# Second-layer attention epilogue spread over more pipeline steps on the vector and Pool engines, with FFN input transposes issued earlier

A Trainium2 kernel in raw Bass, reviewed for correctness before it was run.

## The reference

~~~python
import numpy as np
import jax
import jax.numpy as jnp
def _softmax(x, axis=-1):
    return jax.nn.softmax(x, axis=axis)
def _gelu(x):
    return jax.nn.gelu(x, approximate=True)
def _silu(x):
    return jax.nn.silu(x)
def _sigmoid(x):
    return jax.nn.sigmoid(x)
def _layernorm(x, axis=-1, eps=1e-05):
    m = jnp.mean(x, axis=axis, keepdims=True)
    v = jnp.var(x, axis=axis, keepdims=True)
    return (x - m) / jnp.sqrt(v + eps)
def _scatter_add(tgt, idx, src, axis=0):
    return tgt.at[idx].add(src)
def _segment_sum(src, seg, n):
    return jax.ops.segment_sum(src, seg, n)
kernel_name = 'mk_decoder_preln_d1_seqx_r4_7ad2b5'
def setup_inputs(seed: int=0):
    np.random.seed(seed)
    _w = jnp.asarray
    def _rec_inputs():
        import jax
        import jax.numpy as jnp
        _rk = jax.random.key(seed)
        x = 7.22e-05 + 1 * jax.random.normal(jax.random.fold_in(_rk, 1), (16, 128, 256), jnp.float32)
        _lenS = 128 - jax.random.randint(jax.random.fold_in(_rk, 7), (16,), 0, max(1, 128 // 4) + 1, jnp.int32)
        _lenS2 = 128 - jax.random.randint(jax.random.fold_in(_rk, 8), (16,), 0, max(1, 128 // 4) + 1, jnp.int32)
        _ctx_1024P = jax.random.normal(jax.random.fold_in(_rk, 11), (16, 16, 256), jnp.float32)
        _ctx_1024c = jax.random.dirichlet(jax.random.fold_in(_rk, 511), 0.3 * jnp.ones((16,), jnp.float32), (16, 128))
        _ctx_1024t = jnp.einsum('bsk,bkd->bsd', _ctx_1024c, _ctx_1024P)
        _ctx_1024t = _ctx_1024t * jax.lax.rsqrt(jnp.mean(jnp.square(_ctx_1024t)) + 1e-12) * 0.953939
        ctx_1024 = 4.13588e-05 + 0.999923 * (_ctx_1024t + 0.3 * jax.random.normal(jax.random.fold_in(_rk, 611), (16, 128, 256), jnp.float32))
        return (x, ctx_1024)
    x, ctx_1024 = _rec_inputs()
    def _L0_attn_setup():
        import jax, jax.numpy as jnp
        import numpy as np
        NUM_HEADS = 16
        WINDOW = 64
        LN_EPS = 1e-05
        key = jax.random.key(seed)
        k1, k2, k3 = jax.random.split(key, 3)
        B, L, D = (2, 512, 256)
        x = jax.random.normal(k1, (B, L, D), dtype=jnp.float32)
        w_qkv = jax.random.normal(k2, (3 * D, D), dtype=jnp.float32) * 0.02
        w_out = jax.random.normal(k3, (D, D), dtype=jnp.float32) * 0.02
        gamma = jnp.ones((D,), dtype=jnp.float32)
        beta = jnp.zeros((D,), dtype=jnp.float32)
        return {'x': x, 'w_qkv': w_qkv, 'w_out': w_out, 'gamma': gamma, 'beta': beta}
    _L0_attn_all = _L0_attn_setup()
    _L0_attn_in = {k: v for k, v in _L0_attn_all.items() if k in ('w_qkv', 'w_out', 'gamma', 'beta')}
    del _L0_attn_all
    def _L0_xattn_setup():
        import jax, jax.numpy as jnp
        import numpy as np
        D_MODEL = 256
        NUM_HEADS = 16
        HEAD_DIM = D_MODEL // NUM_HEADS
        B, S = (4, 512)
        key = jax.random.key(seed)
        ks = jax.random.split(key, 6)
        scale = 1.0 / np.sqrt(D_MODEL)
        return {'q': jax.random.normal(ks[0], (B, S, D_MODEL), dtype=jnp.float32), 'k': jax.random.normal(ks[1], (B, S, D_MODEL), dtype=jnp.float32), 'v': jax.random.normal(ks[2], (B, S, D_MODEL), dtype=jnp.float32), 'Wq': jax.random.normal(ks[3], (D_MODEL, D_MODEL), dtype=jnp.float32) * scale, 'Wk': jax.random.normal(ks[4], (D_MODEL, D_MODEL), dtype=jnp.float32) * scale, 'Wv': jax.random.normal(ks[5], (D_MODEL, D_MODEL), dtype=jnp.float32) * scale}
    _L0_xattn_all = _L0_xattn_setup()
    _L0_xattn_in = {k: v for k, v in _L0_xattn_all.items() if k in ('Wq', 'Wk', 'Wv')}
    del _L0_xattn_all
    def _L0_ffn_setup():
        import jax, jax.numpy as jnp
        import numpy as np
        BLOCK = 32
        W_BITS = 4
        ACT_BITS = 16
        def act_qdq(x):
            qmax = 2.0 ** (ACT_BITS - 1) - 1.0
            scale = jnp.maximum(jnp.max(jnp.abs(x)) / qmax, 1e-12)
            return jnp.clip(jnp.round(x / scale), -qmax - 1.0, qmax) * scale
        def fixed_qdq_u16(x):
            scale = 1.0 / 65536.0
            return jnp.clip(jnp.round(x / scale), 0.0, 65535.0) * scale
        def lpbq_dequant(w):
            O, I = w.shape
            qmax = 2.0 ** (W_BITS - 1) - 1.0
            wb = w.reshape(O, I // BLOCK, BLOCK)
            s = jnp.maximum(jnp.max(jnp.abs(wb), axis=-1, keepdims=True) / qmax, 1e-12)
            wq = jnp.clip(jnp.round(wb / s), -qmax - 1.0, qmax) * s
            return wq.reshape(O, I)
        key = jax.random.key(seed)
        k1, k2, k3, k4 = jax.random.split(key, 4)
        B, S, H, I = (2, 1024, 256, 768)
        x = jax.random.normal(k1, (B, S, H), jnp.float32)
        w_gate = jax.random.normal(k2, (I, H), jnp.float32) * 0.02
        w_up = jax.random.normal(k3, (I, H), jnp.float32) * 0.02
        w_down = jax.random.normal(k4, (H, I), jnp.float32) * 0.02
        return {'x': x, 'w_gate': w_gate, 'w_up': w_up, 'w_down': w_down}
    _L0_ffn_all = _L0_ffn_setup()
    _L0_ffn_in = {k: v for k, v in _L0_ffn_all.items() if k in ('w_gate', 'w_up', 'w_down')}
    del _L0_ffn_all
    return {'x': x, 'ctx_1024': ctx_1024, 'L0_attn_w_qkv': _L0_attn_in['w_qkv'], 'L0_attn_w_out': _L0_attn_in['w_out'], 'L0_attn_gamma': _L0_attn_in['gamma'], 'L0_attn_beta': _L0_attn_in['beta'], 'L0_xattn_Wq': _L0_xattn_in['Wq'], 'L0_xattn_Wk': _L0_xattn_in['Wk'], 'L0_xattn_Wv': _L0_xattn_in['Wv'], 'L0_ffn_w_gate': _L0_ffn_in['w_gate'], 'L0_ffn_w_up': _L0_ffn_in['w_up'], 'L0_ffn_w_down': _L0_ffn_in['w_down']}
def reference(x, ctx_1024, L0_attn_w_qkv, L0_attn_w_out, L0_attn_gamma, L0_attn_beta, L0_xattn_Wq, L0_xattn_Wk, L0_xattn_Wv, L0_ffn_w_gate, L0_ffn_w_up, L0_ffn_w_down):
    import jax
    import jax.numpy as jnp
    def _L0_attn_ref(x, w_qkv, w_out, gamma, beta):
        import jax, jax.numpy as jnp
        import numpy as np
        NUM_HEADS = 16
        WINDOW = 64
        LN_EPS = 1e-05
        B, L, D = x.shape
        H = NUM_HEADS
        HD = D // H
        residual = x
        mu = jnp.mean(x, axis=-1, keepdims=True)
        var = jnp.mean(jnp.square(x - mu), axis=-1, keepdims=True)
        xn = (x - mu) * jax.lax.rsqrt(var + LN_EPS) * gamma + beta
        qkv = jnp.einsum('bld,ed->ble', xn, w_qkv).reshape(B, L, 3, H, HD)
        qkv = jnp.transpose(qkv, (2, 0, 3, 1, 4))
        q, k, v = (qkv[0], qkv[1], qkv[2])
        scores = jnp.einsum('bhqd,bhkd->bhqk', q, k) / jnp.sqrt(jnp.float32(HD))
        idx = jnp.arange(L)
        band = jnp.abs(idx[:, None] - idx[None, :]) <= WINDOW // 2
        scores = jnp.where(band[None, None], scores, -jnp.inf)
        attn = jax.nn.softmax(scores, axis=-1)
        out = jnp.einsum('bhqk,bhkd->bhqd', attn, v)
        out = jnp.transpose(out, (0, 2, 1, 3)).reshape(B, L, D)
        return residual + jnp.einsum('bld,ed->ble', out, w_out)
    def _L0_xattn_ref(q, k, v, Wq, Wk, Wv):
        import jax, jax.numpy as jnp
        import numpy as np
        D_MODEL = 256
        NUM_HEADS = 16
        HEAD_DIM = D_MODEL // NUM_HEADS
        B, S = (4, 512)
        b, s, d = q.shape
        qp = jnp.einsum('bsd,ed->bse', q, Wq)
        kp = jnp.einsum('bsd,ed->bse', k, Wk)
        vp = jnp.einsum('bsd,ed->bse', v, Wv)
        qh = qp.reshape(b, s, NUM_HEADS, HEAD_DIM).transpose(0, 2, 1, 3)
        kh = kp.reshape(b, s, NUM_HEADS, HEAD_DIM).transpose(0, 2, 1, 3)
        vh = vp.reshape(b, s, NUM_HEADS, HEAD_DIM).transpose(0, 2, 1, 3)
        scores = jnp.einsum('bhqd,bhkd->bhqk', qh, kh) / jnp.sqrt(jnp.float32(HEAD_DIM))
        attn = jax.nn.softmax(scores, axis=-1)
        att = jnp.einsum('bhqk,bhkd->bhqd', attn, vh)
        return att.reshape(b, s, d)
    def _L0_ffn_ref(x, w_gate, w_up, w_down):
        import jax, jax.numpy as jnp
        import numpy as np
        BLOCK = 32
        W_BITS = 4
        ACT_BITS = 16
        def act_qdq(x):
            qmax = 2.0 ** (ACT_BITS - 1) - 1.0
            scale = jnp.maximum(jnp.max(jnp.abs(x)) / qmax, 1e-12)
            return jnp.clip(jnp.round(x / scale), -qmax - 1.0, qmax) * scale
        def fixed_qdq_u16(x):
            scale = 1.0 / 65536.0
            return jnp.clip(jnp.round(x / scale), 0.0, 65535.0) * scale
        def lpbq_dequant(w):
            O, I = w.shape
            qmax = 2.0 ** (W_BITS - 1) - 1.0
            wb = w.reshape(O, I // BLOCK, BLOCK)
            s = jnp.maximum(jnp.max(jnp.abs(wb), axis=-1, keepdims=True) / qmax, 1e-12)
            wq = jnp.clip(jnp.round(wb / s), -qmax - 1.0, qmax) * s
            return wq.reshape(O, I)
        x = act_qdq(x)
        up = act_qdq(x @ lpbq_dequant(w_up).T)
        gate = act_qdq(x @ lpbq_dequant(w_gate).T)
        sig = fixed_qdq_u16(jax.nn.sigmoid(gate))
        gate = act_qdq(gate * sig)
        o = act_qdq(gate * up)
        return o @ lpbq_dequant(w_down).T
    x = x + _L0_attn_ref(_layernorm(x, axis=-1), L0_attn_w_qkv, L0_attn_w_out, L0_attn_gamma, L0_attn_beta)
    x = x + _L0_xattn_ref(_layernorm(x, axis=-1), ctx_1024, ctx_1024, L0_xattn_Wq, L0_xattn_Wk, L0_xattn_Wv)
    x = x + _L0_ffn_ref(_layernorm(x, axis=-1), L0_ffn_w_gate, L0_ffn_w_up, L0_ffn_w_down)
    return x
_drawn_inputs = setup_inputs
def setup_inputs(seed=0):
    import zlib
    import numpy as np
    out = dict(_drawn_inputs(seed))
    spreads = {'L0_attn_gamma': (1.0, 0.6), 'L0_attn_beta': (0.0, 0.8)}
    factors = {'L0_attn_w_qkv': 6.579,
     'L0_attn_w_out': 6.579,
     'L0_ffn_w_gate': 3.625,
     'L0_ffn_w_up': 3.336,
     'L0_ffn_w_down': 3.312}
    for name, (base, spread) in spreads.items():
        noise = np.random.default_rng([zlib.crc32(name.encode()), seed]).standard_normal(out[name].shape)
        drawn = base * np.exp(spread * noise) if base else spread * noise
        out[name] = jnp.asarray(drawn.astype(out[name].dtype))
    for name, factor in factors.items():
        out[name] = (out[name] * factor).astype(out[name].dtype)
    return out
~~~

## The kernel before

This version passed the check below.

Parts that the change does not touch are left out, as marked.

~~~python
from contextlib import ExitStack
import numpy as np
import concourse.bass as bass
from concourse import mybir
F32 = mybir.dt.float32
BF16 = mybir.dt.bfloat16
ALU = mybir.AluOpType
ACT = mybir.ActivationFunctionType
AX_X = mybir.AxisListType.X
P = 128
D = 256
KT = D // P
HEADS = 16
HD = D // HEADS
WINDOW = 64
LN_EPS = 1e-5
FF = 768
BLOCK = 32
QMAX = 32767.0
WQMAX = 7.0
SIG_LEVELS = 65536.0
SCALE_FLOOR = 1e-12
ROUND = 12582912.0
MASKED = -1e38
ONE_PAIR = float(np.array([0x3F803F80], np.uint32).view(np.float32)[0])
NB = 16
TOK = NB * P
CB = 4
NCH = NB // CB
CT = CB * P
HU = HEADS // 2
UPI = 8
ITERS = NB * 2 // UPI
SLOTS = UPI // 2
SPLIT = 3
COMBOS = [(0, 1), (0, 0), (0, 2), (1, 0), (1, 1), (2, 0)]
STACK = len(COMBOS) * HD
NEG = STACK
VW = HD + 1
FT = FF // P
HALF = TOK // 2
DVE_NORMS = 8
W_PIECES_GU = 2 * FT * D // FF
POOL_ROW = 3
UNIT_HEADS = [[[HU * half + i for i in range(HU)] for half in range(2)],
# ... lines 46 to 51 left out
def decoder_layer(nc, x, ctxT, wqkvT, woT, gamma, beta, xqT, xkT, xvT, w_gate, w_up, w_down, out):
    stacks = [[nc.dram_tensor(f"stack_{l}_{s}", [len(COMBOS), D, TOK], BF16, kind="Internal").ap()
# ... lines 54 to 56 left out
    with ExitStack() as ctx:
        def sb(name, shape, dt=F32):
            return ctx.enter_context(nc.sbuf_tensor(name, shape, dt))
        def sem(name):
            return ctx.enter_context(nc.semaphore(name))
# ... lines 62 to 126 left out
        bank = ctx.enter_context(nc.psum_tensor("bank", [P, 8, 512], F32))
# ... lines 128 to 154 left out
        L = [layer_semaphores(l) for l in range(2)]
# ... lines 156 to 226 left out
        PARTS_OF = [[0, 1, 2, 3], [2, 3, 0, 1]]
        @block.sync
        def _(sp):
            for c in range(NCH):
                sp.dma_start(resid[:, c * CB:(c + 1) * CB, :], x_v[:, c * CB:(c + 1) * CB, :]).then_inc(x_landed[c], 16)
                if c == 0:
                    sp.dma_start(w_qkv[:, :, :], wqkvT.rearrange("(k p) n -> p k n", p=P)).then_inc(w1_landed, 16)
# ... lines 234 to 249 left out
            def store_parts(l, c, which=range(4)):
                s = L[l]
                for pos in which:
# ... lines 253 to 255 left out
                    for part, ready in enumerate((s["hi_ready"], s["mid_ready"], s["lo_ready"])):
# ... lines 257 to 259 left out
                        sp.dma_start(dst.rearrange("c f k -> f c k"),
                                     parts[:, j, part:part + 1, :].to_broadcast([P, k, CT])).then_inc(s["stored"][j], 16)
            def stack_of(l, side, at):
                return stacks[l][side][:, :, at].rearrange("c (d h) k -> (c d) h k", h=HEADS)
# ... lines 264 to 270 left out
            def attention(l):
                s = L[l]
                def step(it, u, exists):
                    if exists(u + 2):
                        sp.wait_ge(s["mT_ready"], it * UPI + u + 3)
                        v = u + 2
                        sp.dma_start(q_stk[NEG:NEG + SPLIT, (v // 2) % SLOTS, HU * (v % 2):HU * (v % 2) + HU, :],
                                     m_T[:, v % 4, :]).then_inc(s["neg_landed"][v % 2], 16)
                    if u >= 0 and u % 2 == 1 and exists(u + UPI):
# ... lines 280 to 283 left out
                        sp.wait_ge(s["v_ready"], 2 * NCH)
                        sp.wait_ge(s["scoresT_done"], it * UPI + u + 1)
                        load_qk(l, b, u // 2)
                        sp.wait_ge(s["pv_done"], it * UPI + u + 1)
                        load_v(l, b, u // 2)
                    if isinstance(it, int) and it == 0:
# ... lines 290 to 295 left out
            for l in range(2):
# ... lines 297 to 304 left out
                if l == 1:
                    sp.wait_ge(L[0]["pv_done"], 2 * NB)
                for b in range(2):
                    load_qk(l, b, b)
                    load_v(l, b, b)
                attention(l)
            for c in range(NCH):
                sp.wait_ge(y_done, CB * (c + 1))
                sp.dma_start(out_v[:, c * CB:(c + 1) * CB, :], resid[:, c * CB:(c + 1) * CB, :]).then_inc(out_landed, 16)
            sp.wait_ge(out_landed, 16 * NCH)
        @block.gpsimd
        def _(pool):
# ... lines 317 to 328 left out
                    pool.wait_ge(band_half, 1)
            pool.wait_ge(consts, 5)
            def add_residual(c):
                pool.wait_ge(applied[0][c], CB)
                for b in range(c * CB, (c + 1) * CB):
                    pool.tensor_tensor(resid[:, b, :], resid[:, b, :], y[:, b, :], ALU.add).then_inc(ln_add, 1)
            def mid_parts(l, c):
                for pos, j in enumerate(PARTS_OF[l]):
                    n = 4 * c + pos
                    pool.wait_ge(L[l]["rest_ready"], n + 1)
                    if c:
                        pool.wait_ge(L[l]["stored"][j], 16 * SPLIT * c)
                    pool.tensor_scalar(parts[:, j, 1, :], rest[:, n % 2, :], 1.0, 0.0, ALU.mult, ALU.add)\
                        .then_inc(L[l]["mid_ready"], 1)
            def neg_parts(l):
                s = L[l]
                def step(it, u, exists):
                    if not exists(u + 3):
                        return
                    v = u + 3
                    n = it * UPI + v
                    m = negm[:, v % 4, :]
                    to = [mparts[:, v % 4, i * HU:(i + 1) * HU] for i in range(SPLIT)]
                    pool.wait_ge(s["max_done"], n + 1)
                    pool.tensor_tensor(to[0], m, zero[:, :], ALU.add).then_inc(s["mchain"], 1)
                    pool.wait_ge(s["mchain"], n * 3 + 1)
                    pool.tensor_tensor(mrest[:, :], m, to[0], ALU.subtract).then_inc(s["mchain"], 1)
                    pool.wait_ge(s["mchain"], n * 3 + 2)
                    pool.tensor_tensor(to[1], mrest[:, :], zero[:, :], ALU.add).then_inc(s["mchain"], 1)
                    pool.wait_ge(s["mchain"], n * 3 + 3)
                    pool.tensor_tensor(to[2], mrest[:, :], to[1], ALU.subtract).then_inc(s["mparts_ready"], 1)
                    pool.wait_ge(s["mparts_ready"], n + 1)
                def add(it, u, exists):
                    if l == 1 and u % 2 == 0 and exists(u - 1):
                        v = u - 2
                        nb = it * SLOTS + v // 2
                        pool.wait_ge(s["norm_done"], nb + 1)
                        r = resid[:, bass.ds(nb, 1), :].rearrange("p b w -> p (b w)")
                        pool.tensor_tensor(r, r, attn[:, v // 2 % 2, :], ALU.add).then_inc(s["resid_done"], 1)
                def both(it, u, exists):
                    step(it, u, exists)
                    add(it, u, exists)
                run_steps(pool, both, 3, 6)
            for kind, rnd, c in POOL_PLAN:
                if kind == "apply":
                    apply_norm(pool, rnd, c)
                elif kind == "add":
                    add_residual(c)
                else:
                    mid_parts(0, c)
            neg_parts(0)
            for c in range(NCH):
                mid_parts(1, c)
            neg_parts(1)
            def all_max(k):
                pool.wait_ge(red_in, k + 1)
                pool.partition_all_reduce(sc[:, 2 * k + 1:2 * k + 2], sc[:, 2 * k:2 * k + 1], P,
                                          bass.bass_isa.ReduceOp.max).then_inc(red_out, 1)
            def unround(v):
                return pool.tensor_scalar(v, v, 1.0, -ROUND, ALU.mult, ALU.add)
            pool.wait_ge(ln_coef, 2 * NCH + 2)
            for b in range(DVE_NORMS, NB):
                if b == DVE_NORMS + 2:
                    all_max(0)
                pool.tensor_scalar(y[:, b, :], resid[:, b, :], rstd[:, b:b + 1], nmr[:, b:b + 1], ALU.mult, ALU.add)\
                    .then_inc(pool_apply, 1)
            all_max(1)
            def gate_int(f):
                pool.wait_ge(g_round, f)
                unround(gate[:, f, :]).then_inc(g_int, 1)
            def sig_integer(f):
                v = sig[:, f % 2, :]
                pool.wait_ge(sig_done, f + 1)
                pool.tensor_scalar(v, v, SIG_LEVELS, ROUND, ALU.mult, ALU.add).then_inc(sig_round, 1)
                pool.wait_ge(sig_round, f)
                unround(v).then_inc(sig_int, 1)
# ... lines 405 to 413 left out
            for f in range(FT):
# ... lines 415 to 419 left out
                if f == POOL_ROW:
# ... lines 421 to 423 left out
                    pool.wait_ge(u_int, 1)
                    pool.tensor_tensor(up[:, f, :], up[:, f, :], gate[:, f, :], ALU.mult).then_inc(o_pool, 1)
            all_max(4)
        @block.scalar
        def _(act):
# ... lines 429 to 433 left out
            def evac_xT(l, c):
# ... lines 435 to 440 left out
                for k in range(KT):
# ... lines 442 to 444 left out
                    else:
                        act.activation(xT[:, c % 2, k, :], bank[:, k, :], ACT.Copy).then_inc(s["xT_ready"], 1)
            def hi_parts(l, c, which):
                s = L[l]
                for pos, j in enumerate(PARTS_OF[l]):
                    if pos in which:
                        n = 4 * c + pos
                        act.wait_ge(s["proj_done"], n + 1)
                        if c:
                            act.wait_ge(s["stored"][j], 16 * SPLIT * c)
                        act.activation(parts[:, j, 0, :], bank[:, 2 + j, :], ACT.Copy).then_inc(s["hi_ready"], 1)
            def evac_v(l, c):
                s = L[l]
# ... lines 458 to 463 left out
            def attention(l):
                s = L[l]
                def step(it, u, exists):
                    n = it * UPI + u
                    if u >= 0 and exists(u):
                        act.wait_ge(s["scoresT_done"], n + 1)
                        if exists(u - 2):
                            act.wait_ge(s["pv_done"], n - 1)
                        act.activation(probT[:, u % 2, :, :], ps_st, ACT.Exp, scale=HD ** -0.5)\
                            .then_inc(s["exp_done"], 1)
                    if l == 0 and exists(u - 1):
                        act.wait_ge(s["pv_done"], n)
                        if exists(u - 3):
                            act.wait_ge(s["oT_done"], n - 2)
                        act.activation(o_sb[:, (u - 1) % 2, :], ps_pv, ACT.Copy).then_inc(s["o_ready"], 1)
                    if exists(u + 2):
                        v = u + 2
                        act.wait_ge(s["mT_done"], n + 3)
                        act.activation(m_T[:, v % 4, :], ps_mt[0:SPLIT * HU, :], ACT.Copy).then_inc(s["mT_ready"], 1)
                    if l == 0 and u % 2 == 0 and exists(u - 4):
                        act.wait_ge(s["aT_done"], it * SLOTS + (u - 4) // 2 + 1)
                        act.activation(attnT[:, :, :], ps_ap[:, 0:D].rearrange("p (k t) -> p k t", k=KT), ACT.Copy)\
                            .then_inc(s["aT_ready"], 1)
# ... lines 487 to 503 left out
            for i in range(9):
# ... lines 505 to 508 left out
                else:
                    dst = w_dnT[:, 2 * (i - 6):2 * (i - 6) + 2, :].rearrange("p f n -> p (f n)")
                act.activation(dst, bank[:, i % 8, :], ACT.Copy).then_inc(w_ready, 1)
            for c in range(NCH):
                for k in range(KT):
# ... lines 514 to 556 left out
        def _(pe):
# ... lines 558 to 600 left out
            def attention(l):
# ... lines 602 to 606 left out
                def scores(it, u):
                    slot = (u // 2) % SLOTS
                    if u % 2 == 0:
                        pe.wait_ge(s["qk_landed"][slot], (it + u // UPI) * 32 + 32)
                    if not (isinstance(it, int) and it * UPI + u == 0):
                        pe.wait_ge(s["max_done"], it * UPI + u)
                    if l == 0:
                        for g in range(2):
# ... lines 615 to 621 left out
                def scores_T(it, u):
                    slot = (u // 2) % SLOTS
                    pe.wait_ge(s["neg_landed"][u % 2], it * (16 * UPI // 2) + 16 * (u // 2 + 1))
                    if not (isinstance(it, int) and it * UPI + u == 0):
                        pe.wait_ge(s["exp_done"], it * UPI + u)
                    if l == 0:
                        for g in range(2):
# ... lines 629 to 635 left out
                def weighted(it, u, has_before):
                    slot = (u // 2) % SLOTS
                    if u % 2 == 0:
                        pe.wait_ge(s["v_landed"][slot], (it + u // UPI) * 16 + 16)
                    pe.wait_ge(s["exp_done"], it * UPI + u + 1)
                    if isinstance(it, int) and it * UPI + u == 0:
                        pe.wait_ge(s["pv_zero"], l + 1)
                    if has_before:
                        if l == 0:
                            pe.wait_ge(s["o_ready"], it * UPI + u)
                        elif u % 2 == 0:
                            pe.wait_ge(s["o_ready"], it * SLOTS + u // 2 - 1)
                    for i in range(HU):
                        h = UNIT_HEADS[l][u % 2][i]
# ... lines 650 to 652 left out
                        ins = pe.matmul(bank[r:r + VW, out_bank, at:at + P], v_slot[:, slot, h, :],
                                        probT[:, u % 2, i, :], start=True, stop=True, skip_group_check=True)
                    ins.then_inc(s["pv_done"], 1)
                def step(it, u, exists):
                    n = it * UPI + u
# ... lines 658 to 663 left out
                    if exists(u + 2):
                        v = u + 2
                        pe.wait_ge(s["mparts_ready"], n + 3)
                        if exists(u + 1):
                            pe.wait_ge(s["mT_ready"], n + 2)
                        pe.transpose(ps_mt[0:SPLIT * HU, :], mparts[:, v % 4, :], ident_b[:, :]).then_inc(s["mT_done"], 1)
                    if l == 0 and exists(u - 2):
                        v = u - 2
                        pe.wait_ge(s["o_ready"], n - 1)
                        if exists(u - 3):
                            pe.wait_ge(s["norm_done"], n - 2)
                        for g in range(2):
                            ins = pe.transpose(ps_ot[:, g * P:(g + 1) * P], o_sb[:, v % 2, g * P:(g + 1) * P], ident[:, :])
                        ins.then_inc(s["oT_done"], 1)
                    if l == 0 and u % 2 == 0 and exists(u - 4):
                        v = u - 4
                        nb = it * SLOTS + v // 2
                        pe.wait_ge(s["norm_done"], it * UPI + v + 2)
                        if exists(v - 2):
                            pe.wait_ge(s["resid_done"], nb)
                        for k in range(KT):
                            ins = pe.transpose(ps_ap[:, k * P:(k + 1) * P], attn[:, (v // 2) % 2, k * P:(k + 1) * P], ident[:, :])
                        ins.then_inc(s["aT_done"], 1)
                    if l == 0 and u % 2 == 1 and exists(u - 5):
                        nb = it * SLOTS + (u - 5) // 2
                        pe.wait_ge(s["aT_ready"], nb + 1)
                        for k in range(KT):
                            ins = pe.matmul(ps_ap[:, 0:D], attnT[:, k, :], w_o[:, k, :], start=(k == 0), stop=(k == KT - 1))
# ... lines 692 to 703 left out
            pe.wait_ge(L[0]["exp_done"], 2 * NB)
            pe.wait_ge(L[0]["norm_done"], 2 * NB)
            for c in range(NCH):
                project(1, c, (0, 1))
# ... lines 708 to 710 left out
                else:
                    pe.wait_ge(L[0]["resid_done"], NB)
                    values(1, c)
                    transpose_x(1, c)
                project(1, c, (2, 3))
            attention(1)
            pe.wait_ge(L[1]["resid_done"], NB)
            pe.wait_ge(wq_done, 3 * (W_PIECES_GU + KT))
            for i in range(9):
                if i == 8:
                    pe.wait_ge(w_ready, 1)
                for j in range(4):
                    if i < 6:
                        k, f = i // 3, (i % 3) * 4 + j
                        src = w_gu[:, f, k * P:(k + 1) * P]
                    else:
                        f, k = 2 * (i - 6) + j // 2, j % 2
                        src = w_dn[:, k, f * P:(f + 1) * P]
                    ins = pe.transpose(bank[:, i % 8, j * P:(j + 1) * P], src, ident[:, :])
                ins.then_inc(w_t, 1)
            def transpose_xq(c):
                pe.wait_ge(xq, c + 1)
                for k in range(KT):
                    n = c * KT + k
                    if n < 4:
                        pe.wait_ge(w_ready, 5 + n)
                    else:
                        pe.wait_ge(xq_ready, n - 3)
                    for i in range(CB):
                        ins = pe.transpose(bank[:, 4 + n % 4, i * P:(i + 1) * P], y[:, c * CB + i, k * P:(k + 1) * P], ident[:, :])
                    ins.then_inc(xq_t, 1)
            transpose_xq(0)
            transpose_xq(1)
            pe.wait_ge(w_ready, 9)
            for n in range(2 * FT * NCH):
                row, half = ff_pair(n // 2)
                c = 2 * half + n % 2
                if n < 2:
                    pe.wait_ge(xq_ready, KT * (c + 1))
                if n == 4:
                    transpose_xq(2)
                    transpose_xq(3)
                    pe.wait_ge(xq_ready, KT * NCH)
                if n >= 8 and n % 2 == 0:
                    pe.wait_ge(ff_evac, n // 2 - 3)
                for k in range(KT):
                    ins = pe.matmul(bank[:, n % 8, :], w_guT[:, k, row * P:(row + 1) * P],
                                    x_intT[:, k, c * CT:(c + 1) * CT], start=(k == 0), stop=(k == KT - 1))
                ins.then_inc(ff_done, 1)
            pe.wait_ge(ff_evac, 4 * FT)
            for b in range(NB):
                pe.wait_ge(o_int, b + 1)
                if b >= 8:
                    pe.wait_ge(y_done, b - 7)
                for f in range(FT):
                    ins = pe.matmul(bank[:, b % 8, 0:D], up[:, f, b * P:(b + 1) * P], w_dnT[:, f, :],
                                    start=(f == 0), stop=(f == FT - 1))
                ins.then_inc(down_done, 1)
        @block.vector
        def _(dve):
            dve.memset(eps[:, :], LN_EPS).then_inc(dve_link, 1)
            dve.memset(rounder[:, :], ROUND).then_inc(dve_link, 1)
            dve.memset(unrounder[:, :], -ROUND).then_inc(dve_link, 1)
            dve.memset(v_all[:, :, :, HD:VW], 1.0).then_inc(consts, 1)
            dve.memset(zero[:, :], 0.0).then_inc(consts, 1)
            dve.memset(k_stk[NEG:NEG + SPLIT, :, :, :].bitcast(F32), ONE_PAIR).then_inc(ones_set, 1)
            dve.wait_ge(dve_link, 3)
            chain = [3]
            def link(ins):
                chain[0] += 1
                ins.then_inc(dve_link, 1)
                dve.wait_ge(dve_link, chain[0])
            def norm_stats(rnd, c):
                src = resid if rnd == 0 else y
                k = LN_ORDER.index((rnd, c))
                if rnd == 0:
# ... lines 787 to 790 left out
                for b in range(c * CB, (c + 1) * CB):
                    dve.bn_stats(stats[:, b, :], src[:, b, :]).then_inc(bn_done, 1)
                dve.wait_ge(bn_done, CB * (k + 1))
                for b in range(c * CB, (c + 1) * CB):
                    dve.bn_aggr(mv[:, b, :], stats[:, b, :]).then_inc(ln_stats, 1)
            def norm_coef(k, a, b):
                dve.wait_ge(ln_sd, k + 1)
                dve.reciprocal(rstd[:, a:b], sd[:, a:b]).then_inc(ln_link, 1)
                dve.wait_ge(ln_link, k + 1)
                dve.scalar_tensor_tensor(out=nmr[:, a:b], in0=mv[:, a:b, 0], scalar=-1.0, in1=rstd[:, a:b],
                                         op0=ALU.mult, op1=ALU.mult).then_inc(ln_coef, 1)
            def low_part(l, n):
                s = L[l]
# ... lines 804 to 807 left out
            def split(l, c, which):
                s = L[l]
                for pos, j in enumerate(PARTS_OF[l]):
# ... lines 811 to 817 left out
                       .then_inc(s["rest_ready"], 1)
                    if n:
                        low_part(l, n - 1)
            def residual_stats(s, nb):
                dve.wait_ge(s["resid_done"], nb + 1)
                dve.bn_stats(stats[:, bass.ds(nb, 1), :], resid[:, bass.ds(nb, 1), :]).then_inc(s["stats_done"], 1)
            def all_moments(s):
                dve.wait_ge(s["stats_done"], NB)
                for b in range(NB):
                    dve.bn_aggr(mv[:, b, :], stats[:, b, :]).then_inc(s["mv_done"], 1)
            def attention(l):
                s = L[l]
                dve.wait_ge(s["rest_ready"], 4 * NCH)
                dve.wait_ge(s["proj_done"], 4 * NCH)
                def step(it, u, exists):
                    n = it * UPI + u
                    if exists(u + 3):
                        v = u + 3
                        dve.wait_ge(s["scores_done"], n + 4)
                        dve.tensor_reduce(negm[:, v % 4, :], ps_s, AX_X, ALU.max, negate=True).then_inc(s["max_done"], 1)
                    if l == 0 and exists(u - 2):
                        v = u - 2
                        hs = HU * (v % 2)
                        dve.wait_ge(s["oT_done"], n - 1)
                        ot = ps_ot.rearrange("p (h w) -> p h w", h=HU)
                        dve.reciprocal(rec[:, v % 2, 0:HU], ot[:, :, HD]).then_inc(s["rec_ready"], 1)
                        dve.wait_ge(s["rec_ready"], n - 1)
                        if exists(v - 4):
                            dve.wait_ge(s["aT_done"], it * SLOTS + v // 2 - 1)
                        dst = attn[:, (v // 2) % 2, hs * HD:(hs + HU) * HD]
                        dve.tensor_tensor(dst.rearrange("p (h w) -> p h w", h=HU), ot[:, :, 0:HD],
                                          rec[:, v % 2, 0:HU].unsqueeze(2).to_broadcast([P, HU, HD]), ALU.mult)\
                           .then_inc(s["norm_done"], 1)
                    if l == 1 and u % 2 == 0 and exists(u - 1):
                        v = u - 2
                        nb = it * SLOTS + v // 2
                        dve.wait_ge(s["pv_done"], n)
                        src = bank[:, 4 + v // 2 % 2, :].rearrange("p (g j i) -> p i g j", g=4, j=HU)
                        before = exists(v - 2)
                        if before:
                            dve.wait_ge(s["resid_done"], nb)
                            rows = resid[:, bass.ds(nb - 1, 1), :]
                        dve.transpose(o_tr[:, :], src).then_inc(s["o_ready"], 1)
                        if before:
                            dve.bn_stats(stats[:, bass.ds(nb - 1, 1), :], rows).then_inc(s["stats_done"], 1)
                        dve.wait_ge(s["o_ready"], nb + 1)
                        ot = o_tr[:, :].rearrange("p (i w) -> p i w", w=32)
                        dve.reciprocal(rec[:, 0, :], ot[:, :, HD]).then_inc(s["rec_ready"], 1)
                        if before:
                            dve.tensor_reduce(rrange[:, 0, bass.ds(nb - 1, 1)], rows, AX_X, ALU.max).then_inc(row_range, 1)
                        dve.wait_ge(s["rec_ready"], nb + 1)
                        dst = attn[:, v // 2 % 2, :]
                        dve.tensor_tensor(dst.rearrange("p (i w) -> p i w", w=HD), ot[:, :, 0:HD],
                                          rec[:, 0, :].unsqueeze(2).to_broadcast([P, HEADS, HD]), ALU.mult)\
                           .then_inc(s["norm_done"], 1)
                        if before:
                            dve.tensor_reduce(rrange[:, 1, bass.ds(nb - 1, 1)], rows, AX_X, ALU.min).then_inc(row_range, 1)
                    if l == 0 and u % 2 == 1 and exists(u - 5):
                        nb = it * SLOTS + (u - 5) // 2
                        dve.wait_ge(s["outp_done"], nb + 1)
                        r = resid[:, bass.ds(nb, 1), :].rearrange("p b w -> p (b w)")
                        dve.tensor_tensor(r, ps_ap[:, 0:D], r, ALU.add).then_inc(s["resid_done"], 1)
                        residual_stats(s, nb)
                def both(it, u, exists):
                    step(it, u, exists)
                    if u == -1:
                        for i in range(l + 1):
                            dve.memset(bank[:, 4 + i, :], 0.0).then_inc(s["pv_zero"], 1)
                    if l == 0 and isinstance(it, int) and it * UPI + u >= 0:
                        k = u if it == 0 else UPI + u
                        if k < 2:
                            weight_scales(k + 1)
                        for i in (2 * (k - 2), 2 * (k - 2) + 1):
                            if 0 <= i < 3 * (W_PIECES_GU + KT):
                                quantise_weights(i)
                run_steps(dve, both, 3, 6)
                if l == 1:
                    residual_stats(s, NB - 1)
                    for i, op in enumerate((ALU.max, ALU.min)):
                        dve.tensor_reduce(rrange[:, i, NB - 1:NB], resid[:, NB - 1, :], AX_X, op).then_inc(row_range, 1)
            W_PIECES = [(w_gu[:, 0:FT, :], 0), (w_gu[:, FT:2 * FT, :], FT * 8), (w_dn[:, :, :], 2 * FT * 8)]
            def weight_scales(i):
                w, at = W_PIECES[i]
                n = w.shape[1] * w.shape[2] // BLOCK
                if i == 0:
                    dve.wait_ge(wf_landed, 48)
                dve.tensor_reduce(ablk[:, at:at + n], w.rearrange("p f (g e) -> p (f g) e", e=BLOCK), AX_X,
                                  ALU.max, apply_absolute_value=True).then_inc(wq_link, 1)
                dve.wait_ge(wq_link, 3 * i + 1)
                dve.tensor_scalar(wscale[:, at:at + n], ablk[:, at:at + n], 1.0 / WQMAX, SCALE_FLOOR, ALU.mult, ALU.max)\
                   .then_inc(wq_link, 1)
                dve.wait_ge(wq_link, 3 * i + 2)
                dve.reciprocal(winv[:, at:at + n], wscale[:, at:at + n]).then_inc(wq_link, 1)
            def quantise_weights(i):
                piece, stage = i // 3, i % 3
                w = w_gu[:, 3 * piece:3 * piece + 3, :] if piece < W_PIECES_GU else w_dn[:, piece - W_PIECES_GU:piece - W_PIECES_GU + 1, :]
                n = FF // BLOCK
                by = (winv, None, wscale)[stage]
                wv = w.rearrange("p f (g e) -> p (f g) e", e=BLOCK)
                if i == 0:
                    dve.wait_ge(wq_link, 9)
                else:
                    dve.wait_ge(wq_done, i)
                if stage == 1:
                    dve.tensor_scalar(wv, wv, ROUND, -ROUND, ALU.add, ALU.add).then_inc(wq_done, 1)
                else:
                    dve.tensor_tensor(wv, wv, by[:, piece * n:(piece + 1) * n].unsqueeze(2).to_broadcast([P, n, BLOCK]),
                                      ALU.mult).then_inc(wq_done, 1)
            for kind, *a in DVE_PLAN:
                if kind == "stats":
                    norm_stats(*a)
# ... lines 929 to 958 left out
            for i in range(2):
                if i == 0:
                    dve.wait_ge(row_range, 2 * NB)
                dve.tensor_tensor(yrange[:, i, :], rrange[:, i, :], rstd[:, :], ALU.mult).then_inc(y_extent, 1)
            dve.wait_ge(y_extent, 2)
            for i in range(2):
                dve.tensor_tensor(yrange[:, i, :], yrange[:, i, :], nmr[:, :], ALU.add).then_inc(y_extent, 1)
            dve.wait_ge(y_extent, 4)
            def largest(k, cells):
                dve.tensor_reduce(sc[:, 2 * k:2 * k + 1], cells, AX_X, ALU.max, apply_absolute_value=True)\
                   .then_inc(red_in, 1)
            def quant_scale(k, cells, prefactor):
# ... lines 971 to 974 left out
                if prefactor is None:
                    link(dve.tensor_scalar(s_, sc[:, 2 * k + 1:2 * k + 2], 1.0 / QMAX, SCALE_FLOOR, ALU.mult, ALU.max))
                    dve.reciprocal(m_, s_).then_inc(scale_ready, 1)
                else:
                    link(dve.tensor_scalar(sc[:, 24:25], sc[:, 2 * k + 1:2 * k + 2], prefactor, 1.0 / QMAX, ALU.mult, ALU.mult))
                    link(dve.tensor_scalar(s_, sc[:, 24:25], SCALE_FLOOR, None, ALU.max))
                    link(dve.reciprocal(sc[:, 25:26], s_))
                    dve.tensor_scalar(m_, sc[:, 25:26], prefactor, None, ALU.mult).then_inc(scale_ready, 1)
                dve.wait_ge(scale_ready, k + 1)
            def quantise_x(c):
# ... lines 985 to 988 left out
                yc = y[:, c * CB:(c + 1) * CB, :]
                dve.tensor_scalar(yc, yc, sc[:, 11:12], ROUND, ALU.mult, ALU.add).then_inc(xq, 1)
            largest(0, yrange[:, :, :].rearrange("p i b -> p (i b)"))
            for b in range(DVE_NORMS):
# ... lines 993 to 1000 left out
            def row_max(cells, v, f, done):
                dve.tensor_reduce(cells[:, f:f + 1], v[:, f, :], AX_X, ALU.max, apply_absolute_value=True).then_inc(done, 1)
            def up_max(f):
                dve.wait_ge(ff_evac, 2 * FT + 2 * f + 2)
                row_max(umax, up, f, ff_abs)
            for m in range(2 * FT):
                dve.wait_ge(ff_evac, m + 1)
                dve.tensor_reduce(gmax[:, m:m + 1], ff_dst(m), AX_X, ALU.max, apply_absolute_value=True).then_inc(ff_abs, 1)
            dve.wait_ge(ff_abs, 2 * FT)
            quant_scale(1, gmax[:, :], sc[:, 10:11])
            link(dve.tensor_scalar(sc[:, 26:27], sc[:, 12:13], 1.0 / SIG_LEVELS, None, ALU.mult))
            dve.tensor_scalar(gate[:, 0, :], gate[:, 0, :], sc[:, 13:14], ROUND, ALU.mult, ALU.add).then_inc(first_done, 1)
            dve.wait_ge(first_done, 1)
            dve.tensor_scalar(gate[:, 0, :], gate[:, 0, :], -ROUND, None, ALU.add).then_inc(first_done, 1)
            dve.wait_ge(sig_done, 1)
            dve.tensor_scalar(sig[:, 0, :], sig[:, 0, :], SIG_LEVELS, ROUND, ALU.mult, ALU.add).then_inc(first_done, 1)
            dve.wait_ge(first_done, 3)
            dve.tensor_scalar(sig[:, 0, :], sig[:, 0, :], -ROUND, None, ALU.add).then_inc(first_done, 1)
            dve.wait_ge(first_done, 4)
            for f in range(FT):
                if f:
                    dve.wait_ge(sig_int, f)
                dve.scalar_tensor_tensor(out=gate[:, f, :], in0=sig[:, f % 2, :], scalar=SIG_LEVELS - 1, in1=gate[:, f, :],
                                         op0=ALU.min, op1=ALU.mult).then_inc(gs_done, 1)
                dve.wait_ge(gs_done, f + 1)
                row_max(pmax, gate, f, gs_abs)
# ... lines 1027 to 1034 left out
            quant_scale(3, pmax[:, :], sc[:, 26:27])
            dve.tensor_scalar(gate[:, 0, :], gate[:, 0, :], sc[:, 17:18], ROUND, ALU.mult, ALU.add).then_inc(first_done, 1)
            link(dve.tensor_scalar(sc[:, 27:28], sc[:, 14:15], sc[:, 16:17], None, ALU.mult))
            done = 0
            for f in range(FT):
                if f == POOL_ROW:
                    dve.wait_ge(o_pool, 1)
                else:
                    dve.wait_ge(u_round, f + 1)
                    dve.wait_ge(gs_int, f + 1)
                    dve.scalar_tensor_tensor(out=up[:, f, :], in0=up[:, f, :], scalar=-ROUND, in1=gate[:, f, :],
                                             op0=ALU.add, op1=ALU.mult).then_inc(o_done, 1)
                    done += 1
                    dve.wait_ge(o_done, done)
# ... lines 1049 to 1063 left out
LN_ORDER = [(0, 0), (1, 0), (0, 1), (0, 2), (1, 1), (1, 2), (0, 3), (1, 3)]
DVE_PLAN = [("stats", 0, 0), ("coef", 0, 0), ("apply", 0, 0), ("stats", 1, 0), ("coef", 1, 0), ("apply", 1, 0),
# ... lines 1066 to 1068 left out
POOL_PLAN = [("add", 0, 0), ("apply", 0, 1), ("add", 0, 1), ("apply", 1, 1), ("mid", 0, 0), ("apply", 0, 2), ("add", 0, 2),
             ("apply", 1, 2), ("mid", 0, 1), ("apply", 0, 3), ("add", 0, 3), ("mid", 0, 2), ("mid", 0, 3)]
ACT_PLAN = [("sqrt", 0, 0), ("sqrt", 1, 0), ("xT", 0, 0), ("sqrt", 0, 1), ("sqrt", 0, 2), ("sqrt", 1, 1), ("hi", 0, 0),
            ("xT", 0, 1), ("v", 0, 0), ("sqrt", 1, 2), ("sqrt", 0, 3), ("hi", 0, 1), ("xT", 0, 2), ("v", 0, 1),
            ("sqrt", 1, 3), ("hi", 0, 2), ("xT", 0, 3), ("v", 0, 2), ("hi", 0, 3), ("v", 0, 3)]
ACT_FF_PLAN = [("round", 1), ("evac", 12), ("sigmoid", 0), ("sigmoid", 1), ("round", 2), ("evac", 13), ("round", 3),
# ... lines 1075 to 1077 left out
ACT_ROUND_PLAN = [("up", 0), ("up", 1), ("up", 2), ("gated", 1), ("gated", 2), ("up", 3), ("gated", 3), ("up", 4),
# ... lines 1079 to 1082 left out
def kernel(x, ctx_1024, L0_attn_w_qkv, L0_attn_w_out, L0_attn_gamma, L0_attn_beta, L0_xattn_Wq, L0_xattn_Wk,
# ... lines 1084 to 1103 left out
    for name, a in laid.items():
        a = np.ascontiguousarray(a)
        arrays[f"in_{name}"] = a
        args.append(nc.dram_tensor(f"in_{name}", a.shape, mybir.dt.from_np(a.dtype), kind="ExternalInput").ap())
    args.append(nc.dram_tensor("out_y", [TOK, D], F32, kind="ExternalOutput").ap())
# ... lines 1109 to 1112 left out
~~~

## The change

The layer-1 epilogue ran transpose, reciprocal, normalise and residual statistics inside one even step, so the vector engine kept waiting on its own results and on Pool. The new code spreads this work: transpose and reciprocal on the odd step, normalise on the next even step, Pool's residual add one step later, and `bn_stats` and the row ranges two blocks behind. In the FFN, the tensor engine transposes input chunks 2 and 3 before matmul 2 rather than before matmul 4, so that their evacuation overlaps useful work.

~~~diff
--- before.py
+++ after.py
@@ -358,14 +358,14 @@
                     pool.wait_ge(s["mchain"], n * 3 + 3)
                     pool.tensor_tensor(to[2], mrest[:, :], to[1], ALU.subtract).then_inc(s["mparts_ready"], 1)
                     pool.wait_ge(s["mparts_ready"], n + 1)
                 def add(it, u, exists):
-                    if l == 1 and u % 2 == 0 and exists(u - 1):
-                        v = u - 2
-                        nb = it * SLOTS + v // 2
+                    if l == 1 and u % 2 == 1 and exists(u - 4):
+                        b = (u - 5) // 2
+                        nb = it * SLOTS + b
                         pool.wait_ge(s["norm_done"], nb + 1)
                         r = resid[:, bass.ds(nb, 1), :].rearrange("p b w -> p (b w)")
-                        pool.tensor_tensor(r, r, attn[:, v // 2 % 2, :], ALU.add).then_inc(s["resid_done"], 1)
+                        pool.tensor_tensor(r, r, attn[:, b % 2, :], ALU.add).then_inc(s["resid_done"], 1)
                 def both(it, u, exists):
                     step(it, u, exists)
                     add(it, u, exists)
                 run_steps(pool, both, 3, 6)
@@ -746,11 +746,12 @@
                 row, half = ff_pair(n // 2)
                 c = 2 * half + n % 2
                 if n < 2:
                     pe.wait_ge(xq_ready, KT * (c + 1))
-                if n == 4:
+                if n == 2:
                     transpose_xq(2)
                     transpose_xq(3)
+                if n == 4:
                     pe.wait_ge(xq_ready, KT * NCH)
                 if n >= 8 and n % 2 == 0:
                     pe.wait_ge(ff_evac, n // 2 - 3)
                 for k in range(KT):
@@ -847,32 +848,36 @@
                         dst = attn[:, (v // 2) % 2, hs * HD:(hs + HU) * HD]
                         dve.tensor_tensor(dst.rearrange("p (h w) -> p h w", h=HU), ot[:, :, 0:HD],
                                           rec[:, v % 2, 0:HU].unsqueeze(2).to_broadcast([P, HU, HD]), ALU.mult)\
                            .then_inc(s["norm_done"], 1)
-                    if l == 1 and u % 2 == 0 and exists(u - 1):
-                        v = u - 2
-                        nb = it * SLOTS + v // 2
-                        dve.wait_ge(s["pv_done"], n)
-                        src = bank[:, 4 + v // 2 % 2, :].rearrange("p (g j i) -> p i g j", g=4, j=HU)
-                        before = exists(v - 2)
-                        if before:
-                            dve.wait_ge(s["resid_done"], nb)
-                            rows = resid[:, bass.ds(nb - 1, 1), :]
-                        dve.transpose(o_tr[:, :], src).then_inc(s["o_ready"], 1)
-                        if before:
-                            dve.bn_stats(stats[:, bass.ds(nb - 1, 1), :], rows).then_inc(s["stats_done"], 1)
-                        dve.wait_ge(s["o_ready"], nb + 1)
-                        ot = o_tr[:, :].rearrange("p (i w) -> p i w", w=32)
-                        dve.reciprocal(rec[:, 0, :], ot[:, :, HD]).then_inc(s["rec_ready"], 1)
-                        if before:
-                            dve.tensor_reduce(rrange[:, 0, bass.ds(nb - 1, 1)], rows, AX_X, ALU.max).then_inc(row_range, 1)
-                        dve.wait_ge(s["rec_ready"], nb + 1)
-                        dst = attn[:, v // 2 % 2, :]
-                        dve.tensor_tensor(dst.rearrange("p (i w) -> p i w", w=HD), ot[:, :, 0:HD],
-                                          rec[:, 0, :].unsqueeze(2).to_broadcast([P, HEADS, HD]), ALU.mult)\
-                           .then_inc(s["norm_done"], 1)
-                        if before:
-                            dve.tensor_reduce(rrange[:, 1, bass.ds(nb - 1, 1)], rows, AX_X, ALU.min).then_inc(row_range, 1)
+                    if l == 1 and u % 2 == 1:
+                        b = (u - 3) // 2
+                        nb = it * SLOTS + b
+                        if exists(u - 2):
+                            dve.wait_ge(s["pv_done"], it * UPI + u - 1)
+                            src = bank[:, 4 + b % 2, :].rearrange("p (g j i) -> p i g j", g=4, j=HU)
+                            dve.transpose(o_tr[:, :], src).then_inc(s["o_ready"], 1)
+                        if exists(u - 7):
+                            dve.wait_ge(s["resid_done"], nb - 1)
+                            dve.bn_stats(stats[:, bass.ds(nb - 2, 1), :], resid[:, bass.ds(nb - 2, 1), :])\
+                               .then_inc(s["stats_done"], 1)
+                        if exists(u - 2):
+                            dve.wait_ge(s["o_ready"], nb + 1)
+                            dve.reciprocal(rec[:, 0, :], o_tr[:, :].rearrange("p (i w) -> p i w", w=32)[:, :, HD])\
+                               .then_inc(s["rec_ready"], 1)
+                    if l == 1 and u % 2 == 0:
+                        b = (u - 4) // 2
+                        nb = it * SLOTS + b
+                        if exists(u - 3):
+                            dve.wait_ge(s["rec_ready"], nb + 1)
+                            ot = o_tr[:, :].rearrange("p (i w) -> p i w", w=32)
+                            dve.tensor_tensor(attn[:, b % 2, :].rearrange("p (i w) -> p i w", w=HD), ot[:, :, 0:HD],
+                                              rec[:, 0, :].unsqueeze(2).to_broadcast([P, HEADS, HD]), ALU.mult)\
+                               .then_inc(s["norm_done"], 1)
+                        if exists(u - 8):
+                            rows = resid[:, bass.ds(nb - 2, 1), :]
+                            for i, op in enumerate((ALU.max, ALU.min)):
+                                dve.tensor_reduce(rrange[:, i, bass.ds(nb - 2, 1)], rows, AX_X, op).then_inc(row_range, 1)
                     if l == 0 and u % 2 == 1 and exists(u - 5):
                         nb = it * SLOTS + (u - 5) // 2
                         dve.wait_ge(s["outp_done"], nb + 1)
                         r = resid[:, bass.ds(nb, 1), :].rearrange("p b w -> p (b w)")
@@ -891,9 +896,8 @@
                             if 0 <= i < 3 * (W_PIECES_GU + KT):
                                 quantise_weights(i)
                 run_steps(dve, both, 3, 6)
                 if l == 1:
-                    residual_stats(s, NB - 1)
                     for i, op in enumerate((ALU.max, ALU.min)):
                         dve.tensor_reduce(rrange[:, i, NB - 1:NB], resid[:, NB - 1, :], AX_X, op).then_inc(row_range, 1)
             W_PIECES = [(w_gu[:, 0:FT, :], 0), (w_gu[:, FT:2 * FT, :], FT * 8), (w_dn[:, :, :], 2 * FT * 8)]
             def weight_scales(i):
~~~

## The check

The check is the build for the chip, then a run in the instruction-level simulator with its race detector on. The run must end, and the outputs must be finite and agree with the reference within bounds. The ways it can end:

A. it passes
B. a data race: two accesses to the same memory (SBUF, PSUM or DRAM) that nothing orders, a PSUM bank conflict among them
C. a semaphore race: a wait that different increments can meet, or an increment or clear that is not ordered with a wait and can change what the wait sees
D. deadlock or hang: instructions wait on each other for ever, whether the build finds the cycle, the simulator stops, or the run times out
E. NaN or inf turns up in an output or on the way
F. wrong values: finite, but they differ from the reference by more than the check allows
G. a read of memory that was never written or still holds another tile's data, or an access out of bounds
H. the build refuses the kernel: no space, an operand or instruction that the hardware rules do not allow, or a check of the builder such as low-precision accumulation
I. the chip stops the program with an error

## The review, before the run

`run_steps` is not shown. From its arguments (3, 6) and the uses of `exists`, the global step g = it*8+u is taken to run from -3 to 37 over 32 units.

**Counts, layer 1**
- Transpose and reciprocal of block nb run at g=2nb+3. `exists(u - 2)` gives g=3..33, which is 16 blocks. The wait `it * UPI + u - 1` equals 2nb+2, so both units have landed.
- Normalise runs at g=2nb+4, g=4..34, 16 times.
- Pool add runs at g=2nb+5, g=5..35, 16 times. Its `attn[:, b % 2, :]` has the right parity, because SLOTS is even and b=-2 maps to 0.
- `bn_stats` runs on block (g-7)/2 at g=7..37, 16 times. At g=37 nb=17, so the wait is `resid_done` >= 16. This replaces the removed `residual_stats(s, NB - 1)` and also protects the last range reductions.
- Row ranges: g=8..36 gives 15 blocks, 30 increments, plus 2 after the loop. That equals `row_range, 2 * NB`.
- The smallest dynamic index is `nb - 2` = 4it-4, which is 0 at it=1.

**Buffers that are ordered**
- `attn`: normalise of nb overwrites the slot that Pool read for nb-2. The preceding odd step waits `resid_done` >= nb-1. Safe.
- `resid` rows: ranges at even g rely on the `resid_done` wait at g-1, which is >= (g-6)/2, exactly enough.
- PSUM banks 4 and 5: `weighted` waits `o_ready` >= nb-1 before refilling the bank of nb-2. Safe.

**Deadlock**
- PE's `weighted` for unit 2nb needs the DVE transpose at g=2nb-1. That needs `scores_done` 2nb+3 and `pv_done` 2nb-2, both from earlier PE work.
- Pool's add of nb needs DVE step 2nb+4. DVE first waits for that add at 2nb+7. There is no cycle.

**FFN move**
- `transpose_xq(2)` and `transpose_xq(3)` write banks 4..7 after `xq_ready` >= 1..4. Matmuls n=2,3 use banks 2,3 and the same chunks as before.
- The full `xq_ready` wait remains at n=4, ahead of banks 4..7. No new dependency on ff matmuls is visible.

**Least trusted: the single buffers `o_tr` and `rec[:, 0, :]`**
- In the old code `dve.wait_ge(s["resid_done"], nb)` stood before `dve.transpose(o_tr[:, :], src)`. Pool raises that count only after `norm_done` >= nb, so the previous normalise had provably finished reading `o_tr` and `rec`.
- Now normalise of block 0 reads `o_tr` at g=4, and the transpose of block 1 overwrites it at g=5. Only `scores_done` and `pv_done` are waited in between.
- `scores_done` >= 9 carries `max_done` up to step 4's reduction, which is issued before the normalise. `pv_done` >= 4 never depends on `norm_done`.
- The `resid_done` wait comes after the transpose and reaches only nb-1, which covers the normalise of nb-2. At nb=1 it does not exist.
- `rec` has the same gap: the reciprocal of nb+1 waits for its own transpose, not for the normalise of nb.

So a write follows a read on the same engine with program order alone. The kernel elsewhere orders such pairs explicitly. In `neg_parts`, `pool.wait_ge(s["mparts_ready"], n + 1)` at the end of the step makes Pool wait for its own last read of `mrest`. DVE also waits on its own `rest_ready` before attention. The programming rules say that same-engine waits are often required. If the detector treats a later DVE write as ordered after an earlier DVE read, this passes; the surrounding style suggests that it does not. `dve.wait_ge(s["norm_done"], nb)` before the transpose would close both gaps.

**Numerics and shapes**
The arithmetic is unchanged; operand views are the same, and nothing new is uninitialised.

Chances: A 0.33, B 0.57, C 0.02, D 0.03, E 0.01, F 0.02, G 0.01, H 0.01, I 0.00.

Forecast: B

## The result

The version failed with a data race.

~~~text
RaceCondition: Single-core race (core 0)
WRITE(o_tr) without proper synchronization with prior op READ(o_tr) which is DVE instruction #365, but this WRITE is only synchronized with DVE instructions through #364.
Prior Instruction I-5630 : DVE TensorTensor wait:S[l1_rec_ready]>=1 out=[dt.float32@attn_set:[[512, 128], [1, 256]]] in=[dt.float32@o_tr_set:[[512, 128], [32, 16], [1, 16]], dt.float32@rec_set:[[32, 128], [1, 16], [0, 16]]] op=AluOpType.mult  update:S[l1_norm_done]++1
Current Instruction I-5634 : DVE StreamTranspose wait:S[l1_pv_done]>=4 out=[dt.float32@o_tr_set:[[512, 128], [1, 512]]] in=[dt.float32@bank_set+2560:[[4096, 128], [1, 16], [16, 32]]]  update:S[l1_o_ready]++1
~~~

## The repair

A later version passed the same check. Against the failing version:

~~~diff
--- before.py
+++ after.py
@@ -848,18 +848,20 @@
                         dst = attn[:, (v // 2) % 2, hs * HD:(hs + HU) * HD]
                         dve.tensor_tensor(dst.rearrange("p (h w) -> p h w", h=HU), ot[:, :, 0:HD],
                                           rec[:, v % 2, 0:HU].unsqueeze(2).to_broadcast([P, HU, HD]), ALU.mult)\
                            .then_inc(s["norm_done"], 1)
                     if l == 1 and u % 2 == 1:
                         b = (u - 3) // 2
                         nb = it * SLOTS + b
                         if exists(u - 2):
                             dve.wait_ge(s["pv_done"], it * UPI + u - 1)
+                            if exists(u - 4):
+                                dve.wait_ge(s["norm_done"], nb)
                             src = bank[:, 4 + b % 2, :].rearrange("p (g j i) -> p i g j", g=4, j=HU)
                             dve.transpose(o_tr[:, :], src).then_inc(s["o_ready"], 1)
                         if exists(u - 7):
                             dve.wait_ge(s["resid_done"], nb - 1)
                             dve.bn_stats(stats[:, bass.ds(nb - 2, 1), :], resid[:, bass.ds(nb - 2, 1), :])\
                                .then_inc(s["stats_done"], 1)
                         if exists(u - 2):
                             dve.wait_ge(s["o_ready"], nb + 1)
                             dve.reciprocal(rec[:, 0, :], o_tr[:, :].rearrange("p (i w) -> p i w", w=32)[:, :, HD])\
~~~

## Why

**The fault.** The layer-1 epilogue has a single buffer `o_tr`. On odd steps `dve.transpose(o_tr[:, :], src)` writes it. On the next even step the normalising `dve.tensor_tensor(attn[:, b % 2, :]...)` reads it as `ot[:, :, 0:HD]`. Two steps after each transpose comes the next one, and nothing before it waits for that read to complete.

**The message, matched to the code.**
- The prior instruction waits `l1_rec_ready>=1`. Normalise waits `rec_ready` >= nb + 1, so this is block nb = 0, at `u` = 4 of `it` = 0. It raises `l1_norm_done` to 1.
- The current instruction waits `l1_pv_done>=4`. The code waits `it * UPI + u - 1`, so the global step is 5 and b = (5 - 3) // 2 = 1. Its source is bank 4 + 1 = 5, and 5 * 512 = 2560 is the printed offset in `bank_set`.

So the transpose of block 1 overwrites `o_tr` while the normalise of block 0 is not known to have finished reading it.

**Why no wait covered it.**
- `pv_done` >= 4 comes from `weighted`, whose printed layer-1 waits are on `v_landed`, `exp_done`, `pv_zero` and `o_ready`. None of these is `norm_done`.
- Step 5 first waits `scores_done` >= 9. The scores of unit 8 wait `max_done` >= 8, which is the reduction issued in step 4 just before the normalise. That fits "through #364" against #365, though the message does not name #364.
- The earlier code had `dve.wait_ge(s["resid_done"], nb)` ahead of the transpose. Pool raises `resid_done` only after waiting `norm_done`, so that wait ordered the reuse indirectly. The change moved it after the transpose and weakened it to nb - 1, under `exists(u - 7)`.

**The repair.** `dve.wait_ge(s["norm_done"], nb)` under `exists(u - 4)` stands directly before the transpose. For nb = 1 it demands `norm_done` >= 1, which is the update of the reported reader. Block 0 has no earlier reader, and the guard leaves it out.

This cures the ordering rather than hiding it, because the writer now waits for the reader's completion. It cannot add a cycle: the normalise of nb - 1 stands one step earlier in the same DVE stream. The wait also precedes the reciprocal that overwrites `rec[:, 0, :]`, so that reuse is ordered too.

The repair is these two lines and nothing else. The rest of the change passed the check unaltered: the Pool add one step later, `bn_stats` and the row ranges two blocks behind, the dropped `residual_stats(s, NB - 1)`, and the earlier `transpose_xq(2)` and `transpose_xq(3)`.

**Not settled.** The message reports one race. Whether `rec` alone would have been reported is not shown. Its overwrite follows `dve.wait_ge(s["o_ready"], nb + 1)`, a wait on a later DVE instruction. The wording "through #364" suggests that such a wait also covers the earlier ones. `run_steps` is left out, so step order is taken from the offsets and from the two printed waits.

## On a chip

Harm on a chip is not shown. The Trainium skill's "VectorE: DVE Perf Modes" measures certain same-engine reads after an unwaited write as stale, and reports that a semaphore or one intervening DVE operation removed it there. It gives no measurement of a write after a read, and here the code puts a `tensor_reduce` between the normalise of block 0 and the transpose of block 1, so the shown evidence supports only the checker's objection.

## The review in hindsight

The review was right, with the same buffer, the same two blocks and the same steps as the message. The deciding step was comparing the old guard with the new one: `dve.wait_ge(s["resid_done"], nb)` used to stand before the transpose, and the review followed it back through Pool to `norm_done`. It then showed that the waits left in its place reach only as far as step 4's reduction, which agrees with "through #364". The wait it proposed is the one in the repair.

One claim is weaker than stated: "`rec` has the same gap". The reciprocal is issued after `dve.wait_ge(s["o_ready"], nb + 1)`, which waits for a DVE instruction later than the normalise. The message counts synchronisation as a prefix of DVE instructions, so that wait may already cover `rec`. No run shows `rec` reported on its own.

## What to carry to other kernels

When a software pipeline is respread over more steps, list every single-buffered scratch tile and name, for each overwrite, the wait that proves its last reader finished. A wait that was moved or weakened may have been ordering a second buffer indirectly, as `resid_done` did here for `o_tr`. Program order on one engine did not satisfy this check for a write after a read; a wait on the reader's own semaphore did.
